# A change to a kernel

A Trainium2 kernel in raw Bass for eight cores. Each change is traced through the code before it is run; then its result is given, and at the end why.

## The inputs

The reference program's inputs, by name, type and shape, before any split over the cores:

~~~text
L0_attn_x: float32 [2, 4096, 4096]
L0_attn_Wq: float32 [4096, 4096]
L0_attn_Wk: float32 [128, 4096]
L0_attn_Wv: float32 [128, 4096]
L0_attn_Wo: float32 [4096, 4096]
L0_ffn_base_W: float32 [4096, 4096]
L0_ffn_router_W: float32 [8, 4096]
L0_ffn_lora_A: float32 [8, 4096, 16]
L0_ffn_lora_B: float32 [8, 16, 4096]
~~~

## The kernel

This version passes the check below. Parts that the changes do not touch are left out, as marked.

~~~python
import contextlib
import math
import numpy as np
import concourse.bass as bass
import concourse.mybir as mybir
from concourse.bass_utils import run_bass_kernel_spmd
F32 = mybir.dt.float32
BF16 = mybir.dt.bfloat16
AF = mybir.ActivationFunctionType
ALU = mybir.AluOpType
AX = mybir.AxisListType
D = 4096
DH = 128
H = 32
TOWN = 1024
TEXT = 1536
NT = 8
NTX = 12
KT = 32
OC = 512
NSLAB = D // OC
EPS = 1e-5
SCALE = 1.0 / float(np.sqrt(DH))
NCORES = 8
ORDER = [2, 3, 4, 5, 6, 7, 8, 9, 0, 1, 10, 11]
NSTEP = 4 * H
FILL_STEPS = 122
NFILL = 56 * KT
LAST = [(6, 0), (6, 1), (6, 2), (7, 0), (7, 1), (7, 2), (6, 3), (7, 3), (6, 4), (7, 4), (6, 5), (7, 5), (6, 6), (7, 6), (6, 7), (7, 7)]
def place(n):
    if n < 112:
        return n // 8, n % 8
    return 8 + LAST[n - 112][0], LAST[n - 112][1]
def _rope_cache(S=4096, Dh=DH, base=10000.0):
    inv_freq = 1.0 / base ** (np.arange(0, Dh, 2, dtype=np.float32) / Dh)
    t = np.arange(S, dtype=np.float32)
    f = np.outer(t, inv_freq)
    cos = np.zeros((S, Dh), dtype=np.float32)
    sin = np.zeros((S, Dh), dtype=np.float32)
    cos[:, 0::2] = np.cos(f); cos[:, 1::2] = np.cos(f)
    sin[:, 0::2] = np.sin(f); sin[:, 1::2] = np.sin(f)
    return cos, sin
def q_unit(U):
    if U < 8:
        return U % 4, U // 4
    return U // 2, U % 2
def q_index(h, half):
    return half * 4 + h if h < 4 else 2 * h + half
def fill_upto(s):
    return min(NFILL, (NFILL * (s + 1) + FILL_STEPS - 1) // FILL_STEPS)
def rope_counts():
    before, after = [], []
# ... lines 53 to 61 left out
def build_program():
    nc = bass.Bass("TRN2", target_bir_lowering=False)
    def din(name, shape, dt=F32):
        return nc.dram_tensor(name, list(shape), dt, kind="ExternalInput").ap()
    x_ext = din("x_ext", (NTX, 4, 128, 1024))
    x_own = din("x_own", (NT, 2, 128, 2048))
    wq_l = din("wq_l", (H, 128, KT, DH))
# ... lines 69 to 74 left out
    sinS = din("sinS", (DH, TOWN))
    ck_l = din("ck_l", (NTX, 128, 2 * DH))
    kb_in = din("kb_in", (128, 2))
    alpha_in = din("alpha_in", (128, 4, 2, 2))
    identity = din("identity", (128, 128))
    out_hbm = nc.dram_tensor("out", [NT, 4, 128, 1024], F32, kind="ExternalOutput").ap()
    z_dram = nc.dram_tensor("z_scratch", [NT, 4, 128, 1024], BF16, kind="Internal").ap()
    xb_dram = nc.dram_tensor("xb_scratch", [NT, 2, 128, 2048], BF16, kind="Internal").ap()
    BASE = 16384 + 64
    RA = BASE
    RB = RA + 65536
    RING = RB + 65536
    MISC = RING + 7 * 8192
    def sb(name, shape, dt, off):
        return nc.alloc_sbuf_tensor_at(name, list(shape), dt, offset=off)
# ... lines 90 to 102 left out
    ve8 = sb("ve8", (128, NT), F32, MISC + 1152)
    M1 = MISC + 1216
    warm = sb("warm", (128, 2), F32, M1 + 22848)
    xst = [sb(f"xst_{i}", (128, D), F32, (RA, RA + 16384, RA + 32768, RB + 32768)[i]) for i in range(4)]
    wkv = sb("wkv", (128, KT, 2 * DH), BF16, RA + 49152)
    attn_T = sb("attn_T", (128, NT, H, 128), BF16, RA)
    ln2T = sb("ln2T", (128, NT, KT, 128), BF16, RA)
    ln1T = [sb(f"ln1T_{i}", (128, KT, 512), BF16, RB + 32768 * i) for i in range(2)]
    proj = sb("proj", (128, NT, D), BF16, RB)
    wq = [sb(f"wq_{i}", (128, KT, DH), BF16, RING + 8192 * i) for i in range(4)]
    R4 = RING + 4 * 8192
    cos_s = sb("cos_s", (128, TOWN), F32, R4)
    sin_s = sb("sin_s", (128, TOWN), F32, R4 + 4096)
    qT = [sb(f"qT_{i}", (128, TOWN), BF16, R4 + 8192 + 2048 * i) for i in range(5)]
    km1 = [sb(f"km1_{i}", (128, DH), BF16, R4 + 16384 + 512 * i) for i in range(2)]
    km2 = [sb(f"km2_{i}", (128, DH), BF16, R4 + 16384 + 256 + 512 * i) for i in range(2)]
    rt1 = [sb(f"rt1_{i}", (128, 512), BF16, R4 + 18432 + 2048 * i) for i in range(2)]
    rt2 = [sb(f"rt2_{i}", (128, 512), BF16, R4 + 18432 + 1024 + 2048 * i) for i in range(2)]
    ck = [sb(f"ck_{i}", (128, 2 * DH), F32, R4 + 22528 + 1024 * i) for i in range(2)]
    piece = [sb(f"piece_{i}", (128, 8, OC), BF16, RING + 8192 * i) for i in range(7)]
    ostage = [sb(f"ostage_{i}", (128, 1024), F32, RA + 4096 * i) for i in range(2 * NT)]
    krT = sb("krT", (128, TEXT), BF16, M1)
    v_sb = sb("v_sb", (128, NTX, DH + 1), BF16, M1 + 3072)
    xt = sb("xt", (128, D), BF16, M1 + 6176)
    hT = sb("hT", (128, KT, 128), BF16, M1 + 14368)
    sig = [sb(f"sig_{i}", (128, 6, 256), BF16, M1 + 6176 + 3072 * i) for i in range(3)]
    blk = [sb(f"blk_{i}", (128, 4, NT, 32), BF16, M1 + 15392 + 2048 * i) for i in range(2)]
    U0 = M1 + 19488
    sm_s = [sb(f"sm_s{i}", (128, 2, 2), F32, U0 + 128 * i) for i in range(2)]
    sm_r = [sb(f"sm_r{i}", (128, 2, 2), F32, U0 + 32 + 128 * i) for i in range(2)]
    sm_u = [sb(f"sm_u{i}", (128, 2, 2), F32, U0 + 64 + 128 * i) for i in range(2)]
    sm_m = [sb(f"sm_m{i}", (128, 2), F32, U0 + 96 + 128 * i) for i in range(2)]
    b1 = [sb(f"b1_{i}", (128, DH), F32, U0 + 256 + 512 * i) for i in range(2)]
    bl = [sb(f"bl_{i}", (128, 2, DH), BF16, U0 + 2304 + 512 * i) for i in range(2)]
    b2 = [sb(f"b2_{i}", (128, DH), F32, U0 + 1280 + 512 * i) for i in range(2)]
    bnp = sb("bnp", (128, NT, 8, 6), F32, M1)
    mx8 = [sb(f"mx8_{i}", (128, 8), F32, M1 + 1536 + 32 * i) for i in range(2)]
    nm1 = [sb(f"nm1_{i}", (128, 1), F32, M1 + 1600 + 32 * i) for i in range(2)]
    e8 = [sb(f"e8_{i}", (128, 8), F32, M1 + 1664 + 32 * i) for i in range(2)]
    g8 = sb("g8", (128, 8), F32, M1 + 1728)
    gs = sb("gs", (128, 1), F32, M1 + 1760)
    rgs = sb("rgs", (128, 1), F32, M1 + 1792)
    w8 = sb("w8", (128, 8), F32, M1 + 1824)
    midg = sb("midg", (128, 128), BF16, M1 + 1856)
    cfin = [sb(f"cfin_{i}", (128, 1), F32, M1 + 2112 + 32 * i) for i in range(2)]
    r2s = sb("r2s", (128, NT), F32, M1 + 2176)
    ar_s = sb("ar_s", (128, KT, 136), BF16, M1 + 2272)
    midgT = sb("midgT", (128, NT, 128), BF16, M1 + 10976)
    bsl = [sb(f"bsl_{i}", (128, OC), BF16, M1 + 13024 + 1024 * i) for i in range(2)]
    xb = [sb(f"xb_{i}", (128, 2048), BF16, M1 + 15072 + 4096 * i) for i in range(2)]
    zst = [sb(f"zst_{i}", (128, 1024), BF16, M1 + 15072 + 2048 * i) for i in range(4)]
    zre = [sb(f"zre_{i}", (128, D), BF16, RA + 8192 * i) for i in range(NT - 3)]
    piece_x = sb("piece_x", (128, 8, OC), BF16, M1 + 2272)
    rope_before, rope_after, rope_done = rope_counts()
    assert rope_done == 4 * 56
    with contextlib.ExitStack() as es:
        ps_all = es.enter_context(nc.psum_tensor("ps_all", [128, 4096], F32))
        ps = [ps_all[:, 512 * i:512 * (i + 1)] for i in range(8)]
        psT = [p.bitcast(BF16) for p in ps]
        GB = [ps[6], ps[7], ps[0], ps[1]]
        def sem(name):
            return nc.alloc_semaphore(name=name)
        s_x = [[sem(f"s_x{i}_{j}") for j in range(4)] for i in range(4)]
        s_const, s_rot, s_id, s_one = sem("s_const"), sem("s_rot"), sem("s_id"), sem("s_one")
        s_ck = [sem("s_ck0"), sem("s_ck1")]
        s_wkv = [sem(f"s_wkv{i}") for i in range(4)]
        s_wq = [sem(f"s_wq{i}") for i in range(4)]
        s_bn, s_mv, s_ve = sem("s_bn"), sem("s_mv"), sem("s_ve")
        s_ln, s_rs, s_nmr = sem("s_ln"), sem("s_rs"), sem("s_nmr")
        s_apa, s_apv = sem("s_apa"), sem("s_apv")
        s_tp, s_tpe = sem("s_tp"), sem("s_tpe")
        s_kv, s_kr, s_vev, s_ktp, s_kte = sem("s_kv"), sem("s_kr"), sem("s_vev"), sem("s_ktp"), sem("s_kte")
        s_q, s_qr, s_qt = sem("s_q"), sem("s_qr"), sem("s_qt")
        s_sc, s_sig, s_av = sem("s_sc"), sem("s_sig"), sem("s_av")
        s_sum, s_rc, s_u, s_um = sem("s_sum"), sem("s_rc"), sem("s_u"), sem("s_um")
        s_b1, s_b2, s_bl = sem("s_b1"), sem("s_b2"), sem("s_bl")
        s_at = [sem("s_at0"), sem("s_at1")]
        s_w = [sem(f"s_w{i}") for i in range(7)]
        s_pc, s_g, s_ev, s_st = sem("s_pc"), sem("s_g"), sem("s_ev"), sem("s_st")
        s_ar = sem("s_ar")
        s_bsl = [sem("s_bsl0"), sem("s_bsl1")]
        s_xbd = sem("s_xbd")
        s_xb = [sem("s_xb0"), sem("s_xb1")]
        s_mv1, s_ve1, s_ln1, s_rs1, s_bi1 = sem("s_mv1"), sem("s_ve1"), sem("s_ln1"), sem("s_rs1"), sem("s_bi1")
        s_nmx, s_mx = sem("s_nmx"), sem("s_mx")
        s_tn, s_z, s_zb, s_mv2, s_v2, s_ln2, s_rs2 = sem("s_tn"), sem("s_z"), sem("s_zb"), sem("s_mv2"), sem("s_v2"), sem("s_ln2"), sem("s_rs2")
        s_sp0 = [sem(f"s_sp0_{i}") for i in range(NT)]
        s_sp1 = sem("s_sp1")
        s_lp, s_lpe = sem("s_lp"), sem("s_lpe")
        s_r, s_ga, s_ex, s_gv, s_mg, s_mt, s_mte = sem("s_r"), sem("s_ga"), sem("s_ex"), sem("s_gv"), sem("s_mg"), sem("s_mt"), sem("s_mte")
        s_fmv, s_fve, s_fln, s_frs, s_fc = sem("s_fmv"), sem("s_fve"), sem("s_fln"), sem("s_frs"), sem("s_fc")
        s_fo, s_add = sem("s_fo"), sem("s_add")
        s_zl = [sem(f"s_zl{i}") for i in range(4)]
        s_os = [[sem(f"s_os{t}_{k}") for k in range(2)] for t in range(NT)]
        s_wx, s_warm = sem("s_wx"), sem("s_warm")
        s_tr, s_mxp = sem("s_tr"), sem("s_mxp")
        s_zr = [sem(f"s_zr{i}") for i in range(NT - 3)]
        def ln1T_tile(k0, k1, i):
            if i < 8:
                return ln1T[i // 4][:, k0:k1, (i % 4) * 128:(i % 4 + 1) * 128]
            return hT[:, k0:k1, :]
        def x_slot(i):
            return i if i < 4 else (i - 4) % 3
        def x_use(i):
            return 1 if i < 4 else (i - 4) // 3 + 2
        def stage(t, k):
            if k < 2:
                return ostage[2 * t + k]
            return ostage[2 * max(t - 1, 0) + k - 2]
        def slot_uses(g):
            return 16 * (g // 7 + 1)
        with nc.Block() as block:
            @block.sync
            def _(sync):
                def load_x(i):
                    for q in range(4):
                        sync.dma_start(out=xst[x_slot(i)][:, 1024 * q:1024 * q + 1024], in_=x_ext[ORDER[i], q]).then_inc(s_x[x_slot(i)][q], 16)
                load_x(0)
                load_x(1)
                sync.dma_start(out=ck[0][:, :], in_=ck_l[0]).then_inc(s_ck[0], 16)
                sync.dma_start(out=ck[1][:, :], in_=ck_l[1]).then_inc(s_ck[1], 16)
                load_x(2)
                load_x(3)
                sync.dma_start(out=kb[:, :], in_=kb_in[:, :]).then_inc(s_const, 16)
                sync.dma_start(out=alpha[:, :, :, :], in_=alpha_in[:, :, :, :]).then_inc(s_const, 16)
                for i in range(4, NTX):
                    before = i - 4 if i < 7 else i - 3
                    sync.wait_ge(s_apa, 2 * before + 2)
                    sync.wait_ge(s_apv, 2 * before + 2)
                    load_x(i)
                    if i == 4:
                        sync.dma_start(out=cos_s[:, :], in_=cosT[:, :]).then_inc(s_rot, 16)
                        sync.dma_start(out=sin_s[:, :], in_=sinS[:, :]).then_inc(s_rot, 16)
                sync.wait_ge(s_mx, NT)
                for a in range(4):
                    for i in range(4):
                        sync.dma_start(out=mx8t[32 * a:32 * a + 32, 2 * i:2 * i + 2], in_=mx8n[32 * i:32 * i + 32, 2 * a:2 * a + 2]).then_inc(s_mxp, 16)
                for h in range(H):
                    sync.wait_ge(s_tr, 4 * (h + 1))
                    for i in range(4 if h < H - 1 else 2):
                        for j in range(4):
                            sync.dma_start(out=attn_T[32 * j:32 * j + 32, 2 * i:2 * i + 2, h, :], in_=blk[h & 1][32 * i:32 * i + 32, j, :, :].rearrange("p (u t) c -> p u (t c)", u=2)).then_inc(s_at[h & 1], 16)
                def load_xb(t, hf):
                    if t >= 1:
                        sync.wait_ge(s_z, 2 * (t - 1) + hf + 1)
                    sync.dma_start(out=xb[hf][:, :], in_=xb_dram[t, hf]).then_inc(s_xb[hf], 16)
                def spill(t, hf):
                    sync.wait_ge(s_z, 2 * t + hf + 1)
                    sync.dma_start(out=z_dram[t, 2 * hf:2 * hf + 2].rearrange("q p c -> p q c"), in_=proj[:, t, 2048 * hf:2048 * hf + 2048].rearrange("p (q c) -> p q c", q=2)).then_inc(s_sp1 if hf else s_sp0[t], 16)
                sync.wait_ge(s_xbd, 32 * NT)
                sync.wait_ge(s_g, 48)
                load_xb(0, 0)
                load_xb(0, 1)
                for t in range(NT):
                    for hf in range(2):
                        if t + 1 < NT:
                            load_xb(t + 1, hf)
                        spill(t, hf)
                for t in range(NT):
                    for k in range(4):
                        sync.wait_ge(s_add, 4 * t + k + 1)
                        sync.dma_start(out=out_hbm[t, k], in_=stage(t, k)[:, :]).then_inc(s_os[t][k // 2], 16)
                for t in range(NT):
                    for k in range(2):
                        sync.wait_ge(s_os[t][k], 32)
            @block.gpsimd
            def _(gpsimd):
                gpsimd.dma_start(out=identB[:, :], in_=identity[:, :]).then_inc(s_id, 16)
                gpsimd.memset(v_sb[:, :, DH:DH + 1], 1.0).then_inc(s_one, 1)
                gpsimd.wait_ge(s_x[2][1], 16)
                for p in range(4):
                    gpsimd.dma_start(out=wkv[:, 8 * p:8 * p + 8, :], in_=wkv_l[p]).then_inc(s_wkv[p], 16)
                for h in range(H):
                    if h < 4:
                        i = 3 + h
                        gpsimd.wait_ge(s_x[x_slot(i)][3], 16 * x_use(i))
                    else:
                        gpsimd.wait_ge(s_q, q_index(h - 4, 1) + 1)
                    gpsimd.dma_start(out=wq[h & 3][:, :, :], in_=wq_l[h]).then_inc(s_wq[h & 3], 16)
                    if 8 <= h < 24:
                        t, hf = (h - 8) // 2, h % 2
                        gpsimd.dma_start(out=xb_dram[t, hf], in_=x_own[t, hf]).then_inc(s_xbd, 16)
                def load_piece(g):
                    if g < 4:
                        gpsimd.wait_ge(s_q, q_index(28 + g, 1) + 1)
                    elif g < 7:
                        gpsimd.wait_ge(s_qt, 64)
                        if g > 4:
                            gpsimd.wait_ge(s_sc, 3 * NSTEP)
                    else:
                        s, pc = (g - 7) // 4, (g - 7) % 4
                        if pc < 3:
                            gpsimd.wait_ge(s_pc, 3 * s + pc + 1)
                        else:
                            gpsimd.wait_ge(s_g, 8 * (s + 1))
                    src = wo_l[g // 4, g % 4] if g < 32 else base_l[(g - 32) // 4, g % 4]
                    gpsimd.dma_start(out=piece[g % 7][:, :, :], in_=src).then_inc(s_w[g % 7], 16)
                for g in range(63):
                    if 36 <= g < 39:
                        gpsimd.wait_ge(s_g, 65 + 2 * (g - 36))
                    load_piece(g)
                    if g == 48:
                        gpsimd.wait_ge(s_r, NT)
                        gpsimd.dma_start(out=piece_x[:, :, :], in_=base_l[7, 3]).then_inc(s_wx, 16)
                    if g == 7:
                        gpsimd.wait_ge(s_av, 2 * NSTEP)
                        gpsimd.dma_start(out=ar_s[:, :, :], in_=ar_l[:, :, :]).then_inc(s_ar, 16)
                    if g >= 32 and g % 4 == 2:
                        s = (g - 32) // 4
                        if s >= 2:
                            gpsimd.wait_ge(s_g, 64 + 8 * (s - 1))
                        gpsimd.dma_start(out=bsl[s & 1][:, :], in_=b_l[s]).then_inc(s_bsl[s & 1], 16)
                for t in range(NT):
                    gpsimd.wait_ge(s_sp0[t], 16)
                gpsimd.wait_ge(s_sp1, 16 * NT)
                for t in range(3):
                    for k in range(4):
                        if t >= 1:
                            gpsimd.wait_ge(s_add, 4 * (t - 1) + k + 1)
                        gpsimd.dma_start(out=zst[k][:, :], in_=z_dram[t, k]).then_inc(s_zl[k], 16)
                for t in range(3, NT):
                    for k in range(2):
                        gpsimd.wait_ge(s_os[t - 2][k], 32)
                    gpsimd.dma_start(out=zre[t - 3][:, :].rearrange("p (q c) -> p q c", q=4), in_=z_dram[t].rearrange("q p c -> p q c")).then_inc(s_zr[t - 3], 16)
            @block.tensor
            def _(tensor):
                def transposes(i, g):
                    G = 4 * i + g
                    tensor.wait_ge(s_apv if g % 2 else s_apa, 2 * i + g // 2 + 1)
                    if G >= 2:
                        tensor.wait_ge(s_tpe, G - 1)
                    for k in range(8):
                        mm = tensor.transpose(psT[G & 1][:, k * 128:(k + 1) * 128], xt[:, (8 * g + k) * 128:(8 * g + k + 1) * 128], identB[:, :])
                    mm.then_inc(s_tp, 1)
                def q_matmul(U, k):
                    h, half = q_unit(U)
                    if k == 0:
                        tensor.wait_ge(s_wq[h & 3], 16 * (h // 4 + 1))
                        if U >= 2:
                            tensor.wait_ge(s_qr, U - 1)
                    mm = tensor.matmul(ps[6 + (U & 1)][:, :], wq[h & 3][:, k, :], ln1T[half][:, k, :], start=(k == 0), stop=(k == KT - 1))
                    if k == KT - 1:
                        mm.then_inc(s_q, 1)
                def kv_matmul(i, k):
                    if k == 0:
                        tensor.wait_ge(s_tpe, 4 * i + 4)
                        if i >= 2:
                            tensor.wait_ge(s_vev, i - 1)
                    if i == 0 and k % 8 == 0:
                        tensor.wait_ge(s_wkv[k // 8], 16)
                    mm = tensor.matmul(ps[2 + (i & 1)][:, 0:256], ln1T_tile(k, k + 1, i)[:, 0, :], wkv[:, k, :], start=(k == 0), stop=(k == KT - 1))
                    if k == KT - 1:
                        mm.then_inc(s_kv, 1)
                def kv(i):
                    for k in range(KT):
                        kv_matmul(i, k)
                def tile_with_query(i, U):
                    for k in range(KT):
                        if k in (0, 16):
                            transposes(i, k // 8)
                            transposes(i, k // 8 + 1)
                        q_matmul(U, k)
                def tile_with_kv(i):
                    for k in range(KT):
                        if k in (0, 16):
                            transposes(i, k // 8)
                            transposes(i, k // 8 + 1)
                        kv_matmul(i - 1, k)
                def k_transpose(i):
                    tensor.wait_ge(s_kr, 2 * i + 2)
                    if i >= 1:
                        tensor.wait_ge(s_kte, i)
                    tensor.matmul(ps[5][:, 0:128], km1[i & 1][:, :], identB[:, :], start=True, stop=False)
                    tensor.matmul(ps[5][:, 0:128], km2[i & 1][:, :], identB[:, :], start=False, stop=True).then_inc(s_ktp, 1)
                def score_unit(s, u):
                    h, c = s // 4, s % 4
                    if u == 0:
                        tensor.wait_ge(s_qt, q_index(h, c // 2) + 1)
                        if s < 4:
                            tensor.wait_ge(s_kte, 12 if c == 3 else 10)
                    if s >= 1:
                        tensor.wait_ge(s_sig, 3 * (s - 1) + u + 1)
                    for jj in range(2):
                        j = 2 * u + jj
                        mm = tensor.matmul(ps[u][:, jj * 256:(jj + 1) * 256], krT[:, 256 * c + 128 * j:256 * c + 128 * j + 128], qT[h % 5][:, 256 * c:256 * c + 256], start=True, stop=True)
                    mm.then_inc(s_sc, 1)
                def weighted(s):
                    h, c = s // 4, s % 4
                    if s == 0:
                        tensor.wait_ge(s_one, 1)
                        tensor.wait_ge(s_kte, NTX)
                        tensor.wait_ge(s_vev, NTX)
                    tensor.wait_ge(s_sig, 3 * s + 3)
                    for qh in range(2):
                        if s >= 1:
                            tensor.wait_ge(s_bl, 2 * (s - 1) + qh + 1)
                        for part in range(3):
                            for jj in range(2):
                                j = 2 * part + jj
                                mm = tensor.matmul(ps[4 + qh][:, 130 * part:130 * part + 129], sig[s % 3][:, j, qh * 128:(qh + 1) * 128], v_sb[:, 2 * c + j, :], start=(jj == 0), stop=(jj == 1))
                        mm.then_inc(s_av, 1)
                def group_matmul(n, k):
                    s, t = place(n)
                    g = 4 * s + k // 8
                    weights = piece_x if g == 63 else piece[g % 7]
                    if t == 0 and k % 8 == 0:
                        if g == 63:
                            tensor.wait_ge(s_wx, 16)
                        else:
                            tensor.wait_ge(s_w[g % 7], slot_uses(g))
                    if k == 0 and n >= 4:
                        tensor.wait_ge(s_ev, n - 3)
                    src = attn_T if n < 64 else ln2T
                    mm = tensor.matmul(GB[n % 4][:, :], src[:, t, k, :], weights[:, k % 8, :], start=(k == 0), stop=(n < 64 and k == KT - 1))
                    if t == 7 and k in (7, 15, 23):
                        mm.then_inc(s_pc, 1)
                    if n < 64 and k == KT - 1:
                        mm.then_inc(s_g, 1)
                def rider(n):
                    s, t = place(n)
                    s -= 8
                    if t == 0:
                        tensor.wait_ge(s_bsl[s & 1], 16 * (s // 2 + 1))
                    tensor.matmul(GB[n % 4][:, :], midgT[:, t, :], bsl[s & 1][:, :], start=False, stop=True).then_inc(s_g, 1)
# ... lines 427 to 450 left out
                k_transpose(6)
                for i in range(8, NTX):
                    tile_with_query(i, i - 4)
                    kv(i)
                    k_transpose(i - 1)
                tensor.wait_ge(s_vev, NTX - 1)
                for u in range(3):
                    score_unit(0, u)
                k_transpose(NTX - 1)
                early = 0
                for s in range(NSTEP):
                    m = fill_upto(s - 1) if s >= 1 else 0
                    end = fill_upto(s)
                    for u in range(3):
                        if 0 < s < NSTEP - 1:
                            score_unit(s + 1, u)
                        stop = min(end, m + 5) if u < 2 else end
                        while m < stop:
                            q_matmul(8 + m // KT, m % KT)
                            m += 1
                        if s == 0:
                            score_unit(1, u)
                    if s >= FILL_STEPS:
                        for _ in range(10):
                            if early % 30 == 0:
                                tensor.wait_ge(s_qr, 63 + early // 30)
                            if early == 0:
                                tensor.wait_ge(s_at[0], 256 * 14)
                                tensor.wait_ge(s_at[1], 256 * 14)
                            if early == 28:
                                tensor.wait_ge(s_at[0], 256 * 15)
                                tensor.wait_ge(s_at[1], 256 * 15)
                            group_matmul(early // 30, early % 30)
                            early += 1
                    weighted(s)
                tensor.wait_ge(s_sig, 3 * NSTEP)
                for n in (2, 3):
                    for k in range(30):
                        group_matmul(n, k)
                tensor.wait_ge(s_at[0], 256 * 16)
                for n in range(4):
                    group_matmul(n, 30)
                tensor.wait_ge(s_at[1], 256 * 16)
                for n in range(4):
                    group_matmul(n, 31)
                def ln2_transposes(t, g):
                    G = 4 * t + g
                    tensor.wait_ge(s_z, 2 * t + g // 2 + 1)
                    if G >= 2:
                        tensor.wait_ge(s_lpe, G - 1)
                    for k in range(8):
                        mm = tensor.transpose(psT[2 + (G & 1)][:, k * 128:(k + 1) * 128], proj[:, t, (8 * g + k) * 128:(8 * g + k + 1) * 128], identB[:, :])
                    mm.then_inc(s_lp, 1)
                def last_three(n):
                    for k0 in range(0, KT, 8):
                        for m in range(n, n + 3):
                            for k in range(k0, k0 + 8):
                                group_matmul(m, k)
                                if m >= 64 and k == KT - 1:
                                    rider(m)
                for k in range(KT):
                    group_matmul(4, k)
                last_three(5)
                for n in range(8, 56, 8):
                    for m in range(n, n + 5):
                        for k in range(KT):
                            group_matmul(m, k)
                    last_three(n + 5)
                for n in range(56, 64):
                    for k in range(KT):
                        if n >= 60 and k in (0, 16):
                            ln2_transposes(n - 60, k // 8)
                            ln2_transposes(n - 60, k // 8 + 1)
                        group_matmul(n, k)
                def router(t):
                    if t == 0:
                        tensor.wait_ge(s_ar, 16)
                    if t >= 2:
                        tensor.wait_ge(s_mte, t - 1)
                    tensor.wait_ge(s_lpe, 4 * t + 4)
                    for k in range(KT):
                        mm = tensor.matmul(ps[4 + (t & 1)][:, 0:136], ln2T[:, t, k, :], ar_s[:, k, :], start=(k == 0), stop=(k == KT - 1))
                    mm.then_inc(s_r, 1)
                def mid_transpose(t):
                    tensor.wait_ge(s_mg, t + 1)
                    tensor.matmul(ps[4 + (t & 1)][:, 256:384], midg[:, :], identB[:, :], start=True, stop=True).then_inc(s_mt, 1)
                def base_first(t):
                    for k in range(KT):
                        if t < 4 and k in (0, 16):
                            ln2_transposes(t + 4, k // 8)
                            ln2_transposes(t + 4, k // 8 + 1)
                        group_matmul(64 + t, k)
                        if k == 23:
                            mid_transpose(t)
                    tensor.wait_ge(s_mte, t + 1)
                    rider(64 + t)
# ... lines 547 to 553 left out
                for n in range(72, 112, 8):
                    for m in range(n, n + 5):
                        for k in range(KT):
                            group_matmul(m, k)
                        rider(m)
                    last_three(n + 5)
                for n in range(112, 128):
                    for k in range(KT):
                        group_matmul(n, k)
                    rider(n)
            @block.vector
            def _(vector):
                def stats_half(i, hf):
                    p = i & 1
                    if i >= 2 and hf == 0:
                        vector.wait_ge(s_nmr, i - 1)
                    for j in range(4 * hf, 4 * hf + 4):
                        if j % 2 == 0:
                            vector.wait_ge(s_x[x_slot(i)][j // 2], 16 * x_use(i))
                        op = vector.bn_stats(bnA[p][:, j, :], xst[x_slot(i)][:, j * 512:(j + 1) * 512])
                    if hf == 1:
                        op.then_inc(s_bn, 1)
                def stats_end(i):
                    p = i & 1
                    vector.wait_ge(s_bn, i + 1)
                    vector.bn_aggr(mv[p][:, :], bnA[p][:, :, :]).then_inc(s_mv, 1)
                    vector.wait_ge(s_mv, i + 1)
                    vector.tensor_scalar(ve[p][:, :], mv[p][:, 1:2], EPS, None, ALU.add)
                    vector.tensor_scalar(nm[p][:, :], mv[p][:, 0:1], -1.0, None, ALU.mult).then_inc(s_ve, 1)
                    if i < NT:
                        vector.tensor_scalar(mx8n[:, 2 * (i % 4) + i // 4:2 * (i % 4) + i // 4 + 1], mv[p][:, 0:1], 1.0, None, ALU.mult).then_inc(s_mx, 1)
                def k_rope(i):
                    p = i & 1
                    kbank = ps[2 + (i & 1)]
                    vector.wait_ge(s_kv, i + 1)
                    vector.wait_ge(s_ck[p], 16 * (i // 2 + 1))
                    if i >= 2:
                        vector.wait_ge(s_ktp, i - 1)
                    vector.tensor_mul(km1[p][:, :], kbank[:, 0:128], ck[p][:, 0:128]).then_inc(s_kr, 1)
                    vector.tensor_mul(km2[p][:, 0:64], kbank[:, 64:128], ck[p][:, 128:192])
                    vector.tensor_mul(km2[p][:, 64:128], kbank[:, 0:64], ck[p][:, 192:256]).then_inc(s_kr, 1)
                def rope_op(U, o):
                    h, half = q_unit(U)
                    p = U & 1
                    bank = ps[6 + p]
                    cols = slice(512 * half, 512 * half + 512)
                    if o == 0:
                        vector.wait_ge(s_q, U + 1)
                        if U == 0:
                            vector.wait_ge(s_rot, 32)
                        if U >= 2:
                            vector.wait_ge(s_qt, U - 1)
                        vector.tensor_mul(rt1[p][:, :], bank[:, :], cos_s[:, cols])
                    elif o == 1:
                        vector.tensor_mul(rt2[p][0:64, :], bank[64:128, :], sin_s[64:128, cols])
                    elif o == 2:
                        vector.tensor_mul(rt2[p][64:128, :], bank[0:64, :], sin_s[0:64, cols]).then_inc(s_qr, 1)
                    else:
                        vector.wait_ge(s_qr, U + 1)
                        if h >= 5:
                            vector.wait_ge(s_sc, 12 * (h - 4))
                        vector.tensor_add(qT[h % 5][:, cols], rt1[p][:, :], rt2[p][:, :]).then_inc(s_qt, 1)
                def stats(i):
                    stats_half(i, 0)
                    stats_half(i, 1)
                    stats_end(i)
                def normalize(i):
                    p = i & 1
                    vector.wait_ge(s_nmr, i + 1)
                    for q in (1, 3):
                        if i >= 1:
                            vector.wait_ge(s_tp, 4 * (i - 1) + q + 1)
                        vector.tensor_scalar(xt[:, 1024 * q:1024 * q + 1024], xst[x_slot(i)][:, 1024 * q:1024 * q + 1024], rs[p][:, :], nmr[p][:, :], ALU.mult, ALU.add).then_inc(s_apv, 1)
                def rope(U):
                    for o in range(4):
                        rope_op(U, o)
                vector.memset(warm[:, :], 1.0).then_inc(s_warm, 1)
                for i in range(3):
                    stats(i)
                    normalize(i)
                stats_half(3, 0)
                k_rope(0)
                stats_half(3, 1)
                stats_end(3)
                normalize(3)
                k_rope(1)
                stats(4)
                k_rope(2)
                normalize(4)
                k_rope(3)
                rope(0)
                stats(5)
                normalize(5)
                rope(1)
                for i in range(5, 7):
                    k_rope(i - 1)
                    stats(i + 1)
                    normalize(i + 1)
                    rope(i - 3)
                stats(8)
                normalize(8)
                k_rope(6)
                for i in range(8, NTX):
                    k_rope(i - 1)
                    if i + 1 < NTX:
                        stats(i + 1)
                        normalize(i + 1)
                    rope(i - 4)
                k_rope(NTX - 1)
                vector.wait_ge(s_const, 32)
                for s in range(NSTEP):
                    h, c = s // 4, s % 4
                    p = s & 1
                    for qh in range(2):
                        vector.wait_ge(s_av, 2 * s + qh + 1)
                        vector.tensor_scalar(sm_s[p][:, qh, :], ps[4 + qh][:, 128:389:260], ps[4 + qh][:, 258:259], None, ALU.add).then_inc(s_sum, 1)
                    vector.wait_ge(s_sum, 2 * s + 2)
                    vector.reciprocal(sm_r[p][:, :, :], sm_s[p][:, :, :]).then_inc(s_rc, 1)
                    vector.wait_ge(s_rc, s + 1)
                    vector.tensor_mul(sm_u[p][:, :, :], sm_r[p][:, :, :], alpha[:, c, :, :]).then_inc(s_u, 1)
                    vector.wait_ge(s_u, s + 1)
                    vector.tensor_add(sm_m[p][:, :], sm_u[p][:, :, 0], sm_u[p][:, :, 1]).then_inc(s_um, 1)
                    for m in range(*rope_before[s]):
                        rope_op(8 + m // 4, m % 4)
                    vector.wait_ge(s_um, s + 1)
                    for qh in range(2):
                        vector.wait_ge(s_b1, 2 * s + qh + 1)
                        vector.scalar_tensor_tensor(b2[qh][:, :], ps[4 + qh][:, 130:258], sm_m[p][:, qh:qh + 1], b1[qh][:, :], ALU.mult, ALU.add).then_inc(s_b2, 1)
                    if s >= 2:
                        vector.wait_ge(s_tr, s - 1)
                    for qh in range(2):
                        vector.wait_ge(s_b2, 2 * s + qh + 1)
                        vector.scalar_tensor_tensor(bl[p][:, qh, :], ps[4 + qh][:, 260:388], sm_u[p][:, qh, 1:2], b2[qh][:, :], ALU.mult, ALU.add).then_inc(s_bl, 1)
                    for m in range(*rope_after[s]):
                        rope_op(8 + m // 4, m % 4)
                    if c == 0 and h >= 2:
                        vector.wait_ge(s_at[h & 1], 256 * (h // 2))
                    vector.wait_ge(s_bl, 2 * s + 2)
                    vector.transpose(blk[h & 1][:, :, 2 * c:2 * c + 2, :].rearrange("p j t c -> p t j c"), bl[p][:, :, :].rearrange("p t (j r) -> p t j r", j=4)).then_inc(s_tr, 1)
                def group_stats(n):
                    s, t = place(n)
                    s %= 8
                    vector.wait_ge(s_ev, n + 1)
                    vector.bn_stats(bnp[:, t, s, :], proj[:, t, s * OC:(s + 1) * OC]).then_inc(s_st, 1)
                vector.wait_ge(s_mxp, 256)
                vector.tensor_scalar(nmx8[:, :], mx8t[:, :], -1.0, None, ALU.mult).then_inc(s_nmx, 1)
                for n in range(56):
                    group_stats(n)
                def small_1(t):
                    group_stats(56 + t)
                    vector.wait_ge(s_st, 57 + t)
                    vector.bn_aggr(mv[0][:, :], bnp[:, t, :, :]).then_inc(s_mv1, 1)
                    vector.wait_ge(s_mv1, t + 1)
                    if t >= 1:
                        vector.wait_ge(s_bi1, t)
                    vector.tensor_scalar(ve[0][:, :], mv[0][:, 1:2], EPS, None, ALU.add)
                    vector.tensor_scalar(nm[0][:, :], mv[0][:, 0:1], -1.0, None, ALU.mult).then_inc(s_ve1, 1)
                def residual(t, hf):
                    cols = slice(2048 * hf, 2048 * hf + 2048)
                    vector.wait_ge(s_xb[hf], 16 * (t + 1))
                    vector.wait_ge(s_tn, 2 * t + hf + 1)
                    vector.tensor_add(proj[:, t, cols], proj[:, t, cols], xb[hf][:, :]).then_inc(s_z, 1)
# ... lines 716 to 726 left out
                def gate_a(t):
                    lg = ps[4 + (t & 1)][:, 128:136]
                    p = t & 1
                    vector.wait_ge(s_r, t + 1)
                    vector.max(mx8[p][:, :], lg).then_inc(s_ga, 1)
                    vector.wait_ge(s_ga, 2 * t + 1)
                    vector.wait_ge(s_rs2, t + 1)
                    vector.tensor_scalar(nm1[p][:, :], mx8[p][:, 0:1], r2s[:, t:t + 1], -1.0, ALU.mult, ALU.mult).then_inc(s_ga, 1)
# ... lines 735 to 749 left out
                for t in range(NT):
# ... lines 751 to 753 left out
                    if t >= 1:
                        early = t - 1 if t < 4 else 2 * t - 5
                        z_stats(early // 2, early % 2)
                    if t == 7:
                        gate_b(0)
# ... lines 759 to 779 left out
                def fin_stats(t, n):
                    p = t & 1
                    vector.wait_ge(s_st, n + 1)
                    vector.bn_aggr(mv[p][:, :], bnp[:, t, :, :]).then_inc(s_fmv, 1)
                    vector.wait_ge(s_fmv, t + 1)
                    if t >= 2:
                        vector.wait_ge(s_fc, t - 1)
                    vector.tensor_add(ve[p][:, :], mv[p][:, 1:2], eps8[:, t:t + 1])
                    vector.tensor_scalar(nm[p][:, :], mv[p][:, 0:1], -1.0, None, ALU.mult).then_inc(s_fve, 1)
                for n in range(112, 128):
                    s, t = place(n)
                    group_stats(n)
                    if s == 15:
                        fin_stats(t, n)
                        for k in range(4):
                            if t < 3:
                                vector.wait_ge(s_zl[k], 16 * (t + 1))
                            else:
                                vector.wait_ge(s_zr[t - 3], 16)
                            vector.wait_ge(s_fo, 4 * t + k + 1)
                            addend = zst[k][:, :] if t < 3 else zre[t - 3][:, 1024 * k:1024 * k + 1024]
                            vector.tensor_add(stage(t, k)[:, :], stage(t, k)[:, :], addend).then_inc(s_add, 1)
            @block.scalar
            def _(scalar):
                scalar.wait_ge(s_warm, 1)
                scalar.activation(out=warm[:, 1:2], in_=warm[:, 0:1], func=AF.Ln)
                def evict_v(i):
                    scalar.wait_ge(s_kr, 2 * i + 2)
                    scalar.activation(out=v_sb[:, ORDER[i], 0:DH], in_=ps[2 + (i & 1)][:, 128:256], func=AF.Copy).then_inc(s_vev, 1)
                    if i + 2 < NTX:
                        scalar.dma_start(out=ck[i & 1][:, :], in_=ck_l[i + 2]).then_inc(s_ck[i & 1], 16)
                def evict_k(i):
                    e = ORDER[i]
                    scalar.wait_ge(s_ktp, i + 1)
                    scalar.activation(out=krT[:, e * 128:(e + 1) * 128], in_=ps[5][:, 0:128], func=AF.Copy).then_inc(s_kte, 1)
                def rstd(k, p):
                    scalar.wait_ge(s_ve, k + 1)
                    scalar.activation(out=ve[p][:, :], in_=ve[p][:, :], func=AF.Ln).then_inc(s_ln, 1)
                    scalar.wait_ge(s_ln, k + 1)
                    if k >= 2:
                        scalar.wait_ge(s_apv, 2 * (k - 1))
                    scalar.activation(out=rs[p][:, :], in_=ve[p][:, :], func=AF.Exp, scale=-0.5).then_inc(s_rs, 1)
                    scalar.wait_ge(s_rs, k + 1)
                    scalar.activation(out=nmr[p][:, :], in_=nm[p][:, :], func=AF.Copy, scale=rs[p][:, :]).then_inc(s_nmr, 1)
                    scalar.wait_ge(s_nmr, k + 1)
                def normalize(i, q):
                    p = i & 1
                    if q == 0:
                        rstd(i, p)
                    if i >= 1:
                        scalar.wait_ge(s_tp, 4 * (i - 1) + q + 1)
                    scalar.activation(out=xt[:, 1024 * q:1024 * q + 1024], in_=xst[x_slot(i)][:, 1024 * q:1024 * q + 1024], func=AF.Identity, scale=rs[p][:, :], bias=nmr[p][:, :]).then_inc(s_apa, 1)
                def evict_ln1(i, g):
                    G = 4 * i + g
                    scalar.wait_ge(s_tp, G + 1)
                    if i >= 9 and g == 0:
                        scalar.wait_ge(s_kv, i)
                    scalar.activation(out=ln1T_tile(8 * g, 8 * g + 8, i), in_=psT[G & 1][:, :], func=AF.Copy).then_inc(s_tpe, 1)
                for i in range(3):
                    normalize(i, 0)
                    normalize(i, 2)
                    for g in range(4):
                        evict_ln1(i, g)
                evict_v(0)
                normalize(3, 0)
                normalize(3, 2)
                for g in range(4):
                    evict_ln1(3, g)
                evict_k(0)
                evict_v(1)
                normalize(4, 0)
                normalize(4, 2)
                evict_k(1)
                evict_v(2)
                for g in range(4):
                    evict_ln1(4, g)
                evict_k(2)
                evict_v(3)
                normalize(5, 0)
                normalize(5, 2)
                for i in range(5, NTX):
                    evict_ln1(i, 0)
                    evict_ln1(i, 1)
                    if i + 1 < NTX:
                        normalize(i + 1, 0)
                    evict_ln1(i, 2)
                    evict_ln1(i, 3)
                    if i + 1 < NTX:
                        normalize(i + 1, 2)
                    evict_v(i - 1)
                    evict_k(i - 2)
                evict_k(NTX - 2)
                evict_v(NTX - 1)
                def sigmoid(s, u):
                    scalar.wait_ge(s_sc, 3 * s + u + 1)
                    if s >= 3 and u == 0:
                        scalar.wait_ge(s_av, 2 * (s - 2))
                    b = 1 if s % 4 == 3 and u == 2 else 0
                    scalar.activation(out=sig[s % 3][:, 2 * u:2 * u + 2, :], in_=ps[u][:, :], func=AF.Sigmoid, scale=SCALE, bias=kb[:, b:b + 1]).then_inc(s_sig, 1)
                def first_part(s):
                    for qh in range(2):
                        if qh == 0:
                            scalar.wait_ge(s_u, s + 1)
                        if s >= 1:
                            scalar.wait_ge(s_b2, 2 * (s - 1) + qh + 1)
                        scalar.activation(out=b1[qh][:, :], in_=ps[4 + qh][:, 0:128], func=AF.Copy, scale=sm_u[s & 1][:, qh, 0:1]).then_inc(s_b1, 1)
                scalar.wait_ge(s_const, 32)
                for u in range(3):
                    sigmoid(0, u)
                evict_k(NTX - 1)
                for s in range(NSTEP):
                    if s + 1 < NSTEP:
# ... lines 892 to 897 left out
                first_part(NSTEP - 1)
                scalar.wait_ge(s_tr, NSTEP)
                for i in range(2, 4):
                    for j in range(4):
                        scalar.dma_start(out=attn_T[32 * j:32 * j + 32, 2 * i:2 * i + 2, H - 1, :], in_=blk[1][32 * i:32 * i + 32, j, :, :].rearrange("p (u t) c -> p u (t c)", u=2)).then_inc(s_at[1], 16)
                def evict(n):
                    s, t = place(n)
                    s %= 8
                    scalar.wait_ge(s_g, n + 1)
                    scalar.activation(out=proj[:, t, s * OC:(s + 1) * OC], in_=GB[n % 4][:, :], func=AF.Copy).then_inc(s_ev, 1)
                def evict_base(t):
                    scalar.wait_ge(s_sp0[t], 16)
                    evict(64 + t)
# ... lines 911 to 923 left out
                def ln2_evict(t, g):
                    G = 4 * t + g
                    scalar.wait_ge(s_lp, G + 1)
                    scalar.activation(out=ln2T[:, t, 8 * g:8 * g + 8, :], in_=psT[2 + (G & 1)][:, :], func=AF.Copy).then_inc(s_lpe, 1)
                def gate_scale(t):
                    scalar.wait_ge(s_v2, t + 1)
                    if t >= 1:
                        scalar.wait_ge(s_rs2, t)
                    scalar.activation(out=ve[1][:, :], in_=ve8[:, t:t + 1], func=AF.Ln).then_inc(s_ln2, 1)
                    scalar.wait_ge(s_ln2, t + 1)
                    scalar.activation(out=r2s[:, t:t + 1], in_=ve[1][:, :], func=AF.Exp, scale=-0.5).then_inc(s_rs2, 1)
                def gate_exp(t):
                    p = t & 1
                    scalar.wait_ge(s_ga, 2 * t + 2)
                    scalar.activation(out=e8[p][:, :], in_=ps[4 + p][:, 128:136], func=AF.Exp, scale=r2s[:, t:t + 1], bias=nm1[p][:, :]).then_inc(s_ex, 1)
                def evict_mid(t):
                    scalar.wait_ge(s_mt, t + 1)
                    scalar.activation(out=midgT[:, t, :], in_=ps[4 + (t & 1)][:, 256:384], func=AF.Copy).then_inc(s_mte, 1)
# ... lines 942 to 998 left out
                def finish(t):
# ... lines 1000 to 1009 left out
                    for k in range(4):
                        if k >= 2 and t < 2:
                            scalar.wait_ge(s_os[0][0 if t == 0 else k // 2], 32)
                        elif k >= 2:
                            scalar.wait_ge(s_os[t - 1][0], 32)
# ... lines 1015 to 1027 left out
    def slabs(w):
        return np.ascontiguousarray(w.T.reshape(4, 8, 128, NSLAB, OC).transpose(3, 0, 2, 1, 4))
# ... lines 1030 to 1073 left out
def kernel(**inputs):
    in_maps = _host_inputs(inputs)
    nc = build_program()
    res = run_bass_kernel_spmd(nc, in_maps, core_ids=list(range(NCORES)))
    out = np.empty((2, 4096, D), dtype=np.float32)
    for core in range(NCORES):
        b, q = core // 4, core % 4
        rows = res.results[core]["out"].transpose(0, 2, 1, 3).reshape(4, 2, 4, 32, D)
        out[b, 1024 * q:1024 * (q + 1)] = rows.transpose(1, 2, 0, 3, 4).reshape(TOWN, D)
    return out
~~~

## The check

Each version is built for the chip and then run in the instruction-level simulator with its race detector on. The run must end, and the outputs must be finite and agree with the reference within bounds. A version can fail by a data race, a semaphore race, a deadlock, NaN or inf, wrong values, a read of memory that it has not written, or a refusal by the build. The simulator fills memory that was never written with NaN and refuses most reads of bytes that still belong to an earlier tile. The race detector takes semaphore waits and drains, with what follows from them, as order. Queue order serves between TensorE's matmuls and transposes, except in the row-tile case below; on another engine it does not order a compute instruction's write after an earlier compute instruction's read, whatever the distance. It also counts as data races, when nothing orders them, two engines on one PSUM bank and 32-partition quadrant, reads included; two matmuls from different row tiles of one tiling mode into one bank and quadrant; and two Pool instructions in which different Q7 cores both read or both write the same 16 partitions, the cores being counted from each operand's start partition. A wait on an engine's compute instruction covers its earlier compute instructions. Most reads of SBUF or PSUM bytes last written under another tensor's name are refused, padding included.

## Change 1, to the kernel above

~~~diff
--- before.py
+++ after.py
@@ -126,7 +126,7 @@
     xt = sb("xt", (128, D), BF16, M1 + 6176)
     hT = sb("hT", (128, KT, 128), BF16, M1 + 14368)
     sig = [sb(f"sig_{i}", (128, 6, 256), BF16, M1 + 6176 + 3072 * i) for i in range(3)]
-    blk = [sb(f"blk_{i}", (128, 4, NT, 32), BF16, M1 + 15392 + 2048 * i) for i in range(2)]
+    blk = [sb(f"blk_{i}", (128, 4, NT, 32), BF16, (M1 + 15392, M1 + 17440, R4 + 22528)[i]) for i in range(3)]
     U0 = M1 + 19488
     sm_s = [sb(f"sm_s{i}", (128, 2, 2), F32, U0 + 128 * i) for i in range(2)]
     sm_r = [sb(f"sm_r{i}", (128, 2, 2), F32, U0 + 32 + 128 * i) for i in range(2)]
@@ -176,7 +176,7 @@
         s_sc, s_sig, s_av = sem("s_sc"), sem("s_sig"), sem("s_av")
         s_sum, s_rc, s_u, s_um = sem("s_sum"), sem("s_rc"), sem("s_u"), sem("s_um")
         s_b1, s_b2, s_bl = sem("s_b1"), sem("s_b2"), sem("s_bl")
-        s_at = [sem("s_at0"), sem("s_at1")]
+        s_at = [sem(f"s_at{i}") for i in range(3)]
         s_w = [sem(f"s_w{i}") for i in range(7)]
         s_pc, s_g, s_ev, s_st = sem("s_pc"), sem("s_g"), sem("s_ev"), sem("s_st")
         s_ar = sem("s_ar")
@@ -241,7 +241,7 @@
                     sync.wait_ge(s_tr, 4 * (h + 1))
                     for i in range(4 if h < H - 1 else 2):
                         for j in range(4):
-                            sync.dma_start(out=attn_T[32 * j:32 * j + 32, 2 * i:2 * i + 2, h, :], in_=blk[h & 1][32 * i:32 * i + 32, j, :, :].rearrange("p (u t) c -> p u (t c)", u=2)).then_inc(s_at[h & 1], 16)
+                            sync.dma_start(out=attn_T[32 * j:32 * j + 32, 2 * i:2 * i + 2, h, :], in_=blk[h % 3][32 * i:32 * i + 32, j, :, :].rearrange("p (u t) c -> p u (t c)", u=2)).then_inc(s_at[h % 3], 16)
                 def load_xb(t, hf):
                     if t >= 1:
                         sync.wait_ge(s_z, 2 * (t - 1) + hf + 1)
@@ -275,7 +275,7 @@
                 for h in range(H):
                     if h < 4:
                         i = 3 + h
-                        gpsimd.wait_ge(s_x[x_slot(i)][3], 16 * x_use(i))
+                        gpsimd.wait_ge(s_x[x_slot(i)][(3, 1, 0, 0)[h]], 16 * x_use(i))
                     else:
                         gpsimd.wait_ge(s_q, q_index(h - 4, 1) + 1)
                     gpsimd.dma_start(out=wq[h & 3][:, :, :], in_=wq_l[h]).then_inc(s_wq[h & 3], 16)
@@ -289,6 +289,8 @@
                         gpsimd.wait_ge(s_qt, 64)
                         if g > 4:
                             gpsimd.wait_ge(s_sc, 3 * NSTEP)
+                        if g == 6:
+                            gpsimd.wait_ge(s_at[2], 256 * 10)
                     else:
                         s, pc = (g - 7) // 4, (g - 7) % 4
                         if pc < 3:
@@ -472,25 +474,29 @@
                             score_unit(1, u)
                     if s >= FILL_STEPS:
                         for _ in range(10):
-                            if early % 30 == 0:
-                                tensor.wait_ge(s_qr, 63 + early // 30)
+                            if early % 28 == 0 and early < 56:
+                                tensor.wait_ge(s_qr, 63 + early // 28)
                             if early == 0:
-                                tensor.wait_ge(s_at[0], 256 * 14)
-                                tensor.wait_ge(s_at[1], 256 * 14)
-                            if early == 28:
-                                tensor.wait_ge(s_at[0], 256 * 15)
-                                tensor.wait_ge(s_at[1], 256 * 15)
-                            group_matmul(early // 30, early % 30)
+                                tensor.wait_ge(s_at[0], 256 * 10)
+                                tensor.wait_ge(s_at[1], 256 * 9)
+                                tensor.wait_ge(s_at[2], 256 * 9)
+                            if early == 56:
+                                tensor.wait_ge(s_at[1], 256 * 10)
+                                tensor.wait_ge(s_at[2], 256 * 10)
+                            if early < 56:
+                                group_matmul(early // 28, early % 28)
+                            else:
+                                group_matmul((early - 56) // 2, 28 + early % 2)
                             early += 1
                     weighted(s)
                 tensor.wait_ge(s_sig, 3 * NSTEP)
                 for n in (2, 3):
                     for k in range(30):
                         group_matmul(n, k)
-                tensor.wait_ge(s_at[0], 256 * 16)
+                tensor.wait_ge(s_at[0], 256 * 11)
                 for n in range(4):
                     group_matmul(n, 30)
-                tensor.wait_ge(s_at[1], 256 * 16)
+                tensor.wait_ge(s_at[1], 256 * 11)
                 for n in range(4):
                     group_matmul(n, 31)
                 def ln2_transposes(t, g):
@@ -651,8 +657,8 @@
                     normalize(i + 1)
                     rope(i - 3)
                 stats(8)
+                k_rope(6)
                 normalize(8)
-                k_rope(6)
                 for i in range(8, NTX):
                     k_rope(i - 1)
                     if i + 1 < NTX:
@@ -686,10 +692,10 @@
                         vector.scalar_tensor_tensor(bl[p][:, qh, :], ps[4 + qh][:, 260:388], sm_u[p][:, qh, 1:2], b2[qh][:, :], ALU.mult, ALU.add).then_inc(s_bl, 1)
                     for m in range(*rope_after[s]):
                         rope_op(8 + m // 4, m % 4)
-                    if c == 0 and h >= 2:
-                        vector.wait_ge(s_at[h & 1], 256 * (h // 2))
+                    if c == 0 and h >= 3:
+                        vector.wait_ge(s_at[h % 3], 256 * (h // 3))
                     vector.wait_ge(s_bl, 2 * s + 2)
-                    vector.transpose(blk[h & 1][:, :, 2 * c:2 * c + 2, :].rearrange("p j t c -> p t j c"), bl[p][:, :, :].rearrange("p t (j r) -> p t j r", j=4)).then_inc(s_tr, 1)
+                    vector.transpose(blk[h % 3][:, :, 2 * c:2 * c + 2, :].rearrange("p j t c -> p t j c"), bl[p][:, :, :].rearrange("p t (j r) -> p t j r", j=4)).then_inc(s_tr, 1)
                 def group_stats(n):
                     s, t = place(n)
                     s %= 8
@@ -855,17 +861,11 @@
                     evict_ln1(4, g)
                 evict_k(2)
                 evict_v(3)
-                normalize(5, 0)
-                normalize(5, 2)
                 for i in range(5, NTX):
-                    evict_ln1(i, 0)
-                    evict_ln1(i, 1)
-                    if i + 1 < NTX:
-                        normalize(i + 1, 0)
-                    evict_ln1(i, 2)
-                    evict_ln1(i, 3)
-                    if i + 1 < NTX:
-                        normalize(i + 1, 2)
+                    normalize(i, 0)
+                    normalize(i, 2)
+                    for g in range(4):
+                        evict_ln1(i, g)
                     evict_v(i - 1)
                     evict_k(i - 2)
                 evict_k(NTX - 2)
~~~

### Trace

1. The diff in order.
   - `blk` gains a third buffer at R4 + 22528, and `s_at` a third semaphore.
   - The sync copies into `attn_T` use `blk[h % 3]` and `s_at[h % 3]`.
   - Four Pool throttle waits before the `wq` loads change quarter.
   - The `load_piece` branch for g == 6 gains a wait on `s_at[2]`.
   - The early output groups on TensorE are split 28 + 28 + 2 + 2, with new `s_at` and `s_qr` waits.
   - VectorE runs `k_rope(6)` before `normalize(8)`.
   - The vector transpose uses modulo 3.
   - The ScalarE loop for tiles 5 to 11 is regrouped.

2. Space for `blk[2]`. One buffer is 4·8·32·2 = 2048 bytes, so it spans R4 + 22528 to R4 + 24576. R4 is RING + 32768, so the end is RING + 57344 = MISC, touching but not crossing it. The same bytes hold `ck_0` and `ck_1` earlier and the tail of `piece[6]` (R4 + 16384 to R4 + 24576) later.

3. Old owner `ck`. The last reader is `k_rope(11)`, which waited on `s_ck`, so every load has landed. The first `blk[2]` write is the transpose at s = 8 on the same engine. Is that write after read ordered by more than the queue? Before it stands `vector.wait_ge(s_bl, 2 * s + 2)`, on a VectorE instruction far later than `k_rope(11)`, and such a wait covers the earlier ones. Each head's four transposes fill columns 0–1, 2–3, 4–5 and 6–7, so the copies read only bytes written under `blk_2`.

4. New owner `piece[6]`. Residue 2 has heads 2, 5, ..., 29, ten of them, each with 16 copies of +16, or 256. The wait `s_at[2], 256 * 10` is therefore all of them, and the load cannot overtake a copy's read. Those copies waited on `s_tr`, which orders the transposes too. Head 29 does not depend on pieces 4 to 6, so this wait makes no cycle.

5. Residues and reuse. Residue 0 has heads 0 to 30, 11 of them; residue 1 has 1 to 31, also 11. Head 3 waits `s_at[0]` at 256, head 17 waits `s_at[2]` at 1280 (heads 2, 5, 8, 11, 14), and head 31 waits `s_at[1]` at 2560. Each equals all earlier heads of that residue. Head h's copies start only after its own transposes, so no later increment can stand in for an earlier one. ScalarE's literal `blk[1]` and `s_at[1]` for H − 1 still agree, since 31 % 3 = 1. Sync gives 128 and ScalarE 128, making 2816 at the end.

6. TensorE's early groups. Steps 122 to 127 give 60 calls. Calls 0–27 are n = 0, k 0–27; calls 28–55 are n = 1, k 0–27; calls 56–59 are (0,28), (0,29), (1,28), (1,29). Nothing repeats or is skipped before the k = 30 and 31 loops. Call 0 waits 10, 9 and 9 heads: up to 27, 25 and 26, exactly 0 to 27. Call 56 adds heads 28 and 29. The closing waits 256 · 11 add 30 and 31. The count waits cannot be met early: head 28 rewrites `blk[1]` only after 2304, head 29 likewise on `s_at[2]`, and head 30 only after 2560 on `s_at[0]`.

7. Accumulation. Groups 0 and 1 are in `ps[6]` and `ps[7]`, both open when calls 56–59 alternate. The Trainium skill's PSUM page says a start clears bits over its own bank only, so the two groups do not disturb each other. Start stays at k = 0, and piece waits fall at k = 0, 8, 16, 24 of n = 0, inside the first 28.

8. The wait for `s_qr` 64 moves from call 30 (s = 125) to call 28 (s = 124), before `weighted(124)`. Can VectorE owe unit 63's third rope operation to its step 124 or later? That would be a cycle. `rope_counts` is left out. Bounds from printed code: unit 63's matmuls end in step 121. Unit 61's end at fill index 1728, step 117, while unit 63 starts at index 1760, within step 119 (`fill_upto(119)` = 1763), and needs `s_qr` 62. So unit 61's rope is done by vector step 118, one step after its matmuls. The unchanged call 0 likewise needs unit 62 by step 121, two after step 119. The same lag places unit 63 by 122 or 123. This supports the wait but does not prove it, as the table is unseen.

9. Pool throttles. Tiles 3, 4, 5, 6 use slots 3, 0, 1, 2, with quarters 3, 1, 0, 0 and values 16, 32, 32, 32. `wq` lies in RING and shares no bytes with `xst`, so these waits guard no data; each value is reached by `load_x` without help from Pool.

10. The ScalarE regrouping. Iteration i now runs normalize(i), four evictions, `evict_v(i - 1)`, `evict_k(i - 2)`, and only then normalize(i + 1). At i = 7 `evict_v(6)` needs `k_rope(6)`; the old vector order would have held at `s_nmr` ≥ 9 in `normalize(8)`, which comes from ScalarE's next iteration. The vector hunk moves `k_rope(6)` ahead, breaking that cycle. At i = 8 `evict_v(7)` needs `k_rope(7)`, which precedes `normalize(9)`. At i = 9 `k_rope(8)` follows `rope(4)`, whose query is in `tile_with_query(8, 4)`. At i = 10 `k_rope(9)` follows `rope(5)`, in tile 9. The last, `k_rope(11)`, matches the final `evict_v`.

11. TensorE against that. `k_transpose(6)` is printed before tile 8, and it needs `k_rope(6)`, so `kv(6)` precedes tile 8's transposes. For i = 9, `evict_k(7)` needs `k_transpose(7)`, printed after `kv(8)` and before tile 9. Tiles 5 to 7 are in lines 427 to 450, left out. In the old order VectorE's `k_rope(4)` preceded `normalize(6)`, so `kv(4)` precedes `transposes(6, 1)`. Old `evict_k(3)` preceded `evict_ln1(6, 0)`, which frees the bank for `transposes(6, 2)`. The printed tile functions issue transposes 0 and 1 together and contain no `k_transpose`, so if tile 6 uses one, both lie before it. Tile 7 is alike.

12. Data order after regrouping. `xt` rewrites keep their `s_tp` waits; `rs` rewrites keep `s_apv`, and the wait on `s_ln` covers ScalarE's own earlier reads. `stats(8)` still holds `s_nmr` ≥ 7 before reusing parity 0. `k_rope(6)` waits `s_kv`, `s_ck` and `s_ktp` ≥ 5, all met before tile 8. Banks 2 and 3 keep their `s_kr` and `s_vev` handshakes.

13. Weighing. No race, count error or stale read emerged. The riskiest new access is the reuse of `ck` bytes by `blk[2]` and then by `piece[6]`, closed by `vector.wait_ge(s_bl, 2 * s + 2)` and `gpsimd.wait_ge(s_at[2], 256 * 10)`. What remains is a deadlock through the unseen rope table or the unseen tile order, both made unlikely by the bounds above. The forecast is a pass.

Verdict before the run: it passes the check (chance of passing: 88 in 100).

### Result

The version passed the check. It also gave the right result on a Trainium2 chip.

## Why change 1 passed

A near version deadlocked:

~~~text
DeadlockException: Deadlock detected!
simulate(): machine quiescent with 5 timeline(s) still parked — deadlock:
  Core 0: DVE waits for ACT, ACT waits for DVE.
  Core 0: DVE is stuck at I-12790 (EventSemaphore, just before kernel.py:632): s_nmr (Sem135) is 8 and must be >= 9. ACT I-17159 (Activation, kernel.py:829) would add 1, but comes 11 instructions after I-17148, where ACT is stuck; 3 more instructions would add to it.
  Core 0: ACT is stuck at I-17148 (EventSemaphore, just before kernel.py:814): s_kr (Sem141) is 12 and must be >= 14. DVE I-12798 (TensorTensor, kernel.py:598) would add 1, but comes 8 instructions after I-12790, where DVE is stuck; 11 more instructions would add to it.
[cut]
~~~

From that version to this one:

~~~diff
--- before.py
+++ after.py
@@ -658,6 +658,6 @@
                     rope(i - 3)
                 stats(8)
+                k_rope(6)
                 normalize(8)
-                k_rope(6)
                 for i in range(8, NTX):
                     k_rope(i - 1)
~~~

The riskiest edit is ScalarE's regrouped loop. Iteration 7 now issues `evict_v(6)` before iteration 8 starts `normalize(8, 0)`. `evict_v(6)` waits for `s_kr` at 2·6 + 2 = 14, whose last increments come from VectorE's `k_rope(6)`. VectorE's `normalize(8)` waits for `s_nmr` at 9, which ScalarE supplies only through `rstd` in iteration 8.

The near version kept `normalize(8)` before `k_rope(6)`. Its message shows the cycle: DVE held with `s_nmr` at 8, ACT held with `s_kr` at 12, and each missing increment behind the other's wait. Twelve is `k_rope(0)` to `k_rope(5)` at two each. Placing `k_rope(6)` between `stats(8)` and `normalize(8)` is the only difference, and it lets both counts arrive. From tile 8 on, the vector loop already issues `k_rope(i - 1)` before `normalize(i + 1)`. In the kernel before the change the old order was safe, because ScalarE issued `normalize(i + 1, 0)` before `evict_v(i - 1)`.

The deciding rule, from the message and the code's waits, is that an engine held at a wait never reaches its later increments.

The third buffer's reuse is closed by `vector.wait_ge(s_at[h % 3], 256 * (h // 3))` and `gpsimd.wait_ge(s_at[2], 256 * 10)`.

The trace in hindsight. The forecast was right. Step 10 decided it: it derived the exact cycle that the near version then showed.

Step 1 is false in "Four Pool throttle waits … change quarter": `(3, 1, 0, 0)[h]` keeps quarter 3 for h = 0, so three change. Step 9 is false in "without help from Pool": later `load_x` calls follow normalizations that wait on `s_tp`, and those transposes read `identB`, which Pool loads. That load is issued before the throttle waits, so no cycle follows.

Step 8 rested on the left-out `rope_counts`, and step 11 on TensorE's left-out lines. The pass settles that neither produces a deadlock in this version.

To carry over. When one engine's tile loop is regrouped, list what each wait now precedes, and check at every hand-over between unrolled code and loop that the partner engine issues the matching increment before its own wait on the regrouped engine.
